# A change to a kernel

A Trainium2 kernel in raw Bass. Each change is traced through the code before it is run; then its result is given, and at the end why.

## The inputs

From the reference program:

~~~python
kernel_name = 'mk_adaln_ffn_d2_seqx_r8_5d5998'
~~~

The reference program's inputs, by name, type and shape:

~~~text
x: float32 [64, 32, 512]
itok_B_8_3872: int32 [64]
itok_B_2_6: int32 [64]
L0_cond_log_dt: float32 [32]
L0_cond_C: float32 [32, 64, 2]
L0_cond_log_A_real: float32 [32, 64]
L0_cond_A_imag: float32 [32, 64]
L0_cond_D: float32 [32]
L0_ffn_weight: float32 [512, 512]
L0_ffn_lora_A: float32 [8, 512, 16]
L0_ffn_lora_B: float32 [8, 16, 512]
L0_ffn_gw1: float32 [32, 512]
L0_ffn_gb1: float32 [32]
L0_ffn_ln_gamma: float32 [32]
L0_ffn_ln_beta: float32 [32]
L0_ffn_gw2: float32 [8, 32]
L0_ffn_gb2: float32 [8]
L1_cond_W_gate: float32 [1376, 512]
L1_cond_W_up: float32 [1376, 512]
L1_cond_W_down: float32 [512, 1376]
L1_cond_A_gate: float32 [1, 16, 16, 512]
L1_cond_B_gate: float32 [1, 16, 1376, 16]
L1_cond_A_up: float32 [1, 16, 16, 512]
L1_cond_B_up: float32 [1, 16, 1376, 16]
L1_cond_A_down: float32 [1, 16, 16, 1376]
L1_cond_B_down: float32 [1, 16, 512, 16]
L1_ffn_gate_w: float32 [16, 512]
L1_ffn_w_gate_up: float32 [16, 256, 512]
L1_ffn_w_down: float32 [16, 512, 128]
L1_ffn_shared_w_gate_up: float32 [1024, 512]
L1_ffn_shared_w_down: float32 [512, 512]
~~~

## The kernel

This version passes the check below. Parts that the changes do not touch are left out, as marked.

~~~python
import concourse.bass as bass
from concourse import mybir
from contextlib import ExitStack
F32 = mybir.dt.float32
F32R = mybir.dt.float32r
I32 = mybir.dt.int32
U32 = mybir.dt.uint32
ALU = mybir.AluOpType
ACT = mybir.ActivationFunctionType
AX_X = mybir.AxisListType.X
P = 128
B, H, D = 64, 32, 512
N = B * H
DC = D // P
NS = 64
RL, QL = 32, D // 32
NT, TW = N // 512, 512
NJ = N // P
BT = TW // H
E0, R0, G0 = 8, 16, 32
# ... lines 21 to 25 left out
E1, I1, S1 = 16, 128, 512
SC = S1 // P
NB = -(-((2 * N + E1 * (P - 1)) // P) // 4) * 4
# ... lines 29 to 38 left out
MAGIC = 12582912.0
# ... lines 40 to 42 left out
def conditioned_blocks(nc, x_heads, s4_par, s4_d, lens, adapters, w0, gw1, gb1_d, lng_d, lnb_d,
                       gw2, gb2_d, w_la, w_st, w_bd, w_sh, gw_d, w_eg, w_ed, out):
    ctx = ExitStack()
    with ctx:
        def sem(name):
            return ctx.enter_context(nc.semaphore(name))
        base = -(-nc.sbuf_base // 32) * 32
        ctx.enter_context(nc.sbuf_tensor("arena", [P, 206 * 256], F32))
        def at(name, kb, cols, dt=F32):
            return nc.alloc_sbuf_tensor_at(name, [P, cols], dt, offset=base + int(kb * 1024))
        bank = [ctx.enter_context(nc.psum_tensor(f"bank{i}", [P, 512], F32)) for i in range(8)]
        ident = at("ident", 0, P)
        ones = at("ones", 0.5, P)
        before = at("before", 1, P)
# ... lines 57 to 59 left out
        slot_u = at("slot_u", 3.25, 2 * NJ, U32)
        gate1 = at("gate1", 3.375, 2 * NJ)
        blk_e = at("blk_e", 3.5, NB, I32)
        tok_id = at("tok_id", 3.75, NJ, U32)
        slot_tok = at("slot_tok", 3.875, NB, U32)
        gwT = at("gwT", 4.25, DC * E1)
        gw1T = at("gw1T", 4.5, DC * G0)
        gb1 = at("gb1", 5, G0)
        lng = at("lng", 5.125, G0)
        lnb = at("lnb", 5.25, G0)
        gb2 = at("gb2", 5.375, E0)
# ... lines 71 to 78 stand in the diff
        y_lo = at("y_lo", 80, DC * TW, F32R)
        toep = at("toep", 88, 2 * CH * D)
# ... lines 81 to 86 left out
        kx = at("kx", 147, 2 * H, I32)
        len_i = at("len_i", 147.25, B, I32)
        ad_i = at("ad_i", 147.5, B, I32)
# ... lines 90 to 93 left out
        a_int = at("a_int", 148.375, AC, I32)
# ... lines 95 to 106 left out
        d_pad = at("d_pad", 185, H * RL)
        d_row = at("d_row", 189, H)
# ... lines 109 to 114 stand in the diff
        rs = at("rs", 146, 8 * NJ)
        ga = at("ga", 146.5, NJ * E0)
        mv = at("mv", 147, NJ * 8)
        mi = at("mi", 147.5, NJ * 8, U32)
        i2 = at("i2", 148, 2 * NJ)
        oh = at("oh", 148.125, 2 * NJ * E0)
        wk = at("wk", 149.125, 2 * NJ * E0)
        cn = at("cn", 150.125, 2 * E0)
        w_te = at("w_te", 150.25, NJ * E0)
        w_exp = at("w_exp", 190, NJ * E0 * R0)
        wT = at("wT", 152, N)
# ... lines 126 to 130 left out
        x1T = at("x1T", 174, NT * DC * TW)
        cT = at("cT", 8, NT * DC * TW)
# ... lines 133 to 152 left out
        sw_hi = at("sw_hi", 70, 2 * SH_W, F32R)
        sw_lo = at("sw_lo", 82, 2 * SH_W, F32R)
# ... lines 155 to 160 stand in the diff
        j2 = at("j2", 172, 2 * NJ)
        dl = at("dl", 172.125, 2 * NJ)
        oh1 = at("oh1", 172.5, 2 * NJ * E1)
        ohs = at("ohs", 174.5, NJ * E1)
        sc_a = at("sc_a", 175.5, NJ * E1)
        sc_b = at("sc_b", 176.5, NJ * E1)
        pos1 = at("pos1", 177.5, NJ * E1)
# ... lines 168 to 174 stand in the diff
        c_tok = at("c_tok", 190, 4 * D)
        xg = at("xg", 40, 4 * D)
# ... lines 177 to 185 left out
        x1_dram = nc.dram_tensor("x1_dram", (N, D), F32, kind="Internal").ap()
        c_dram = nc.dram_tensor("c_dram", (N, D), F32, kind="Internal").ap()
        y_dram = nc.dram_tensor("y_dram", (NB * P, D), F32, kind="Internal").ap()
        st_dram = nc.dram_tensor("st_dram", (NB * P, 1), U32, kind="Internal").ap()
# ... lines 190 to 227 left out
        const_done = sem("const_done")
        conv_done = sem("conv_done")
# ... lines 230 to 235 stand in the diff
        h_norm = sem("h_norm")
        hT_ready = sem("hT_ready")
# ... lines 238 to 243 left out
        w_ready = sem("w_ready")
        wexp_done = sem("wexp_done")
# ... lines 246 to 276 left out
        acthi_done = sem("acthi_done")
        act_split = sem("act_split")
# ... lines 279 to 292 stand in the diff
        sw_hi_done = sem("sw_hi_done")
        sw_split = sem("sw_split")
# ... lines 295 to 325 left out
        def over_lags(col, n):
# ... lines 327 to 332 stand in the diff
                   sup_ready: 1, ssilu_done: 1, sprod_done: 1, base_done: 4, sw_split: 4,
# ... lines 334 to 337 left out
        def _(sp):
# ... lines 339 to 342 left out
            sp.dma_start(gw1T[:, :], gw1).then_inc(small_in, 16)
            sp.dma_start(gwT[:, :], gw_d).then_inc(small_in, 16)
# ... lines 345 to 349 left out
            for i in range(4):
                sp.dma_start(gw2bd[G0 * i:G0 * (i + 1), E0 * i:E0 * (i + 1)], gw2).then_inc(small_in, 16)
            sp.dma_start(kpad[:, D:KPW], zeros[0:H, :]).then_inc(kpad_out, 16)
            sp.dma_start(st_dram.rearrange("(p b) o -> p (b o)", p=P), zeros[:, 0:NB].bitcast(U32)).then_inc(list_zero, 16)
# ... lines 354 to 363 left out
            sp.wait_ge(wT_evac, NT)
            sp.dma_start(la_raw[:, :], w_la).then_inc(la_in, 16)
            sp.dma_start(bd_raw[:, :], w_bd).then_inc(bd_in, 16)
            sp.wait_ge(x1_ready, 4 * NT)
# ... lines 368 to 372 left out
            sp.wait_ge(st_used, NT * FC + 2)
            with sp.Fori(0, NT // 2) as it:
                for s in range(2 * SC):
# ... lines 376 to 378 left out
                    if s % SC == 2:
                        sp.wait_ge(csplit, it * 2 * DC + (s // SC + 1) * DC)
                        sp.dma_start(cT[:, bass.ds((it * 2 + s // SC) * (DC * TW), DC * TW)]
# ... lines 382 to 384 left out
            with sp.Fori(0, NB // 4) as it:
# ... lines 386 to 394 left out
        def _(pool):
# ... lines 396 to 400 left out
            def link(ins):
# ... lines 402 to 407 stand in the diff
            g.iota(a_int[:, :], pattern=[[P, AC]], base=0, channel_multiplier=1).then_inc(iota_done, 1)
# ... lines 409 to 415 left out
            link(g.affine_select(out=d_row[0:QL, :], in_=d_row[0:QL, :], compare_op=ALU.is_ge, fill=0.0, base=1 - QL,
# ... lines 417 to 425 left out
            link(g.memset(ident[:, :], 0.0))
            link(g.affine_select(out=ident[:, :], in_=ident[:, :], compare_op=ALU.not_equal, fill=1.0, base=0,
# ... lines 428 to 431 left out
            link(g.iota(e_iota[:, :], pattern=[[1, E1]], base=0, channel_multiplier=0, **allow))
# ... lines 433 to 450 stand in the diff
            for q in c_out:
# ... lines 452 to 455 left out
            for b in range(NB):
                if b >= 4:
                    pool.wait_ge(xgT_ready, b - 3)
                g.indirect_dma_start(out=xg[:, (b % 4) * D:(b % 4 + 1) * D], out_offset=None, in_=c_dram,
                                     in_offset=bass.IndirectOffsetOnAxis(slot_tok[:, b:b + 1], 0),
                                     bounds_check=N - 1).then_inc(xg_in[b % 4], 16)
            for q in y_out:
                pool.wait_ge(q, 16 * (NB // 4 + 1))
            for j in range(NJ):
# ... lines 465 to 467 left out
                g.indirect_dma_start(out=y1[:, u * D:(u + 1) * D], out_offset=None, in_=y_dram,
                                     in_offset=bass.IndirectOffsetOnAxis(slot_u[:, j:j + 1], 0),
                                     bounds_check=NB * P - 1).then_inc(y1_in[u], 16)
                if j >= 4:
                    pool.wait_ge(fma2_done, j - 3)
                g.indirect_dma_start(out=y2[:, u * D:(u + 1) * D], out_offset=None, in_=y_dram,
                                     in_offset=bass.IndirectOffsetOnAxis(slot_u[:, NJ + j:NJ + j + 1], 0),
                                     bounds_check=NB * P - 1).then_inc(y2_in[u], 16)
        @block.scalar
        def _(act):
# ... lines 478 to 482 left out
            a.activation(smv(TANH), smv(AR), ACT.Tanh, scale=0.5).then_inc(tanh_done, 1)
            act.wait_ge(ang_ready, 1)
            a.activation(sn[:, :], ang[:, :], ACT.Sin).then_inc(sin_done, 1)
            a.activation(sh[:, :], ang[:, FW:AW], ACT.Sin, scale=0.5).then_inc(sin_done, 1)
# ... lines 487 to 489 left out
            a.copy(w0_hi[:, :], w0_raw[:, :]).then_inc(w0_hi_done, 1)
            def split_y(t):
                act.wait_ge(y_used, t + 1)
                for c in range(DC):
                    a.copy(y_hi[:, c * TW:(c + 1) * TW], yT[:, bass.ds(t * TW + c * N, TW)]).then_inc(yhi_done, 1)
            act.wait_ge(conv_free, 2 * NG + 4)
            split_y(0)
            act.wait_ge(var_done, 1)
# ... lines 498 to 503 stand in the diff
            def finish_tile(t):
                act.wait_ge(tf_done, t + 2)
                a.copy(t_hi[:, :], t_f[:, :]).then_inc(thi_done, 1)
                if t is not NT - 1:
                    split_y(t + 1)
                else:
                    act.wait_ge(la_in, 16)
                    a.copy(la_hi[:, :], la_raw[:, :]).then_inc(la_hi_done, 1)
                    act.wait_ge(bd_in, 16)
                    a.copy(bd_hi[:, :], bd_raw[:, :]).then_inc(bd_hi_done, 1)
                for m in range(DC):
                    act.wait_ge(x1t_done, t * 4 + (m + 5))
                    a.copy(x1T[:, bass.ds(t * (DC * TW) + m * TW, TW)], x1_t[:, m * TW:(m + 1) * TW]).then_inc(x1t_copied, 1)
                for s in range(4):
                    act.wait_ge(x1tok_ready, t * 4 + (s + 2))
                    act.wait_ge(x1_out[s], t * 16 + 16)
                    a.copy(x1_tok[:, s * D:(s + 1) * D], bank[s % 2][:, :]).then_inc(x1tok_evac, 1)
                    act.wait_ge(x1tok_evac, t * 4 + (s + 3))
                    act.dma_start(x1_dram[bass.ds(t * TW + s * P, P), :], x1_tok[:, s * D:(s + 1) * D]).then_inc(x1_out[s], 16)
            with act.Fori(0, NT - 1) as t:
                finish_tile(t)
            finish_tile(NT - 1)
            def down_lora_hi(it, u):
                for q in range(AC):
                    act.wait_ge(taf_done, it * (2 * LQ) + (LQ * u + 2 * AC + q + 1))
                    a.copy(td_hi[:, q * TW:(q + 1) * TW], ta_f[:, :]).then_inc(tahi_done, 1)
            def evac_c(it, u):
                for m in range(DC):
                    act.wait_ge(c_ready, it * (2 * DC) + (u * DC + m + 1))
                    a.copy(cT[:, bass.ds((it * 2 + u) * (DC * TW) + m * TW, TW)], bank[m][:, :]).then_inc(c_evac, 1)
            def split_x(t):
                for c in range(DC):
                    a.copy(x_hi[:, c * TW:(c + 1) * TW], x1T[:, bass.ds(t * (DC * TW) + c * TW, TW)]).then_inc(xhi_done, 1)
            def hi_gate_up(it, s):
# ... lines 538 to 540 left out
                a.copy(st_hi[:, b * ST_W:b * ST_W + GU], st_raw[:, b * ST_W:b * ST_W + GU]).then_inc(st_hi_done, 1)
            with act.Fori(0, NT // 2) as it:
                for u in range(2):
# ... lines 544 to 551 left out
                    for q in range(2 * AC):
                        act.wait_ge(taf_done, it * (2 * LQ) + (LQ * u + q + 1))
                        a.copy(ta_hi[:, q * TW:(q + 1) * TW], ta_f[:, :]).then_inc(tahi_done, 1)
                    for f in range(FC):
# ... lines 556 to 558 left out
                        a.copy(st_hi[:, b * ST_W + GU:(b + 1) * ST_W],
# ... lines 560 to 566 left out
                        a.copy(act_hi[:, b * TW:(b + 1) * TW], prod_s[:, :]).then_inc(acthi_done, 1)
                down_lora_hi(it, 1)
# ... lines 569 to 582 stand in the diff
                act.wait_ge(sup_ready, it * (2 * SC) + max(s, 1))
                a.copy(sw_hi[:, b * SH_W:b * SH_W + SGU], sw_raw[:, b * SH_W:b * SH_W + SGU]).then_inc(sw_hi_done, 1)
            with act.Fori(0, NT // 2) as it:
                shared_hi_gate_up(it, 0)
                for u in range(2):
                    t = it * 2 + u
                    act.wait_ge(sup_ready, it * (2 * SC) + (u * SC + 1))
                    for c in range(DC):
                        a.copy(x_hi[:, c * TW:(c + 1) * TW], cT[:, bass.ds(t * (DC * TW) + c * TW, TW)]).then_inc(chi_done, 1)
                    for i in range(SC):
# ... lines 593 to 597 left out
                        a.copy(sw_hi[:, b * SH_W + SGU:(b + 1) * SH_W],
# ... lines 599 to 602 left out
                        a.copy(act_hi[:, b * TW:(b + 1) * TW], prod_s[:, :]).then_inc(sacthi_done, 1)
            def evac_x(b4, u, k):
                act.wait_ge(xgT_ready, b4 + (u + 1))
                a.copy(xgT[:, (u % 4) * D:(u % 4 + 1) * D], bank[u % 2][:, :]).then_inc(xgT_evac, 1)
# ... lines 607 to 622 left out
        def _(dve):
            v = nc.vector
            count = [0]
            def link(ins):
                count[0] += 1
                ins.then_inc(dve_step, 1)
                dve.wait_ge(dve_step, count[0])
# ... lines 630 to 707 left out
            link(v.tensor_scalar(a_int[:, :], a_int[:, :], 4, None, ALU.logical_shift_right))
# ... lines 709 to 717 left out
            v.tensor_tensor(w0_lo[:, :], w0_raw[:, :], w0_hi[:, :].bitcast(F32), ALU.subtract).then_inc(w0_split, 1)
            mask_h = mask_len[:, :].rearrange("p (m b) -> p m b", m=DC).unsqueeze(1).broadcast_to([P, 2, DC, B])
            y_heads = yT[:, :].rearrange("p (m b h) -> p h m b", m=DC, b=B)
# ... lines 721 to 727 left out
            def split_y(t):
                for c in range(DC):
                    cs = slice(c * TW, (c + 1) * TW)
# ... lines 731 to 743 stand in the diff
            link(v.tensor_reduce(rsv(MU), h3(hh[:, :]), AX_X, ALU.add))
            link(v.tensor_scalar(rsv(MU), rsv(MU), 1.0 / G0, None, ALU.mult))
            link(v.tensor_tensor(h3(hh[:, :]), h3(hh[:, :]), over_k(rsv(MU), G0), ALU.subtract))
            link(v.tensor_tensor(hq[:, :], hh[:, :], hh[:, :], ALU.mult))
            link(v.tensor_reduce(rsv(VAR), h3(hq[:, :]), AX_X, ALU.add))
            v.tensor_scalar(rsv(VAR), rsv(VAR), 1.0 / G0, 1e-5, ALU.mult, ALU.add).then_inc(var_done, 1)
# ... lines 750 to 755 left out
            link(v.tensor_tensor(h3(hh[:, :]), h3(hh[:, :]), over_k(rsv(RC), G0), ALU.mult))
            link(v.tensor_tensor(h3(hh[:, :]), h3(hh[:, :]), over_j(lng[:, :]), ALU.mult))
            link(v.tensor_tensor(h3(hh[:, :]), h3(hh[:, :]), over_j(lnb[:, :]), ALU.add))
# ... lines 759 to 762 left out
            link(v.tensor_tensor(h3(ga[:, :]), h3(bank[2][:, 0:NJ * E0]), over_j(gb2[:, :]), ALU.add))
            for j in range(NJ):
                last = v.max(mv[:, 8 * j:8 * j + 8], ga[:, E0 * j:E0 * j + E0])
            link(last)
            for j in range(NJ):
                last = v.max_index(mi[:, 8 * j:8 * j + 8], mv[:, 8 * j:8 * j + 8], ga[:, E0 * j:E0 * j + E0])
# ... lines 769 to 772 left out
            v.tensor_tensor(rsv(DL), mv3[:, 0, :], mv3[:, 1, :], ALU.subtract).then_inc(dl_ready, 1)
            v.tensor_tensor(oh[:, :].rearrange("p (x e) -> p x e", e=E0),
                            i2[:, :].unsqueeze(2).broadcast_to([P, 2 * NJ, E0]),
                            e_iota[:, 0:E0].unsqueeze(1).broadcast_to([P, 2 * NJ, E0]), ALU.is_equal).then_inc(oh_ready, 1)
# ... lines 777 to 780 left out
            link(v.tensor_tensor(wk[:, :].rearrange("p (x e) -> p x e", e=E0), oh[:, :].rearrange("p (x e) -> p x e", e=E0),
                                 i2[:, :].unsqueeze(2).broadcast_to([P, 2 * NJ, E0]), ALU.mult))
            dve.wait_ge(cnt_ready, 1)
            link(v.tensor_reduce(cn[:, :].rearrange("p (k e) -> p k e", k=2),
                                 bank[2][:, NJ * E0:3 * NJ * E0].rearrange("p (k j e) -> p k e j", k=2, j=NJ), AX_X, ALU.add))
            link(v.tensor_scalar(cn[:, :], cn[:, :], float(CAP0), 1.0 / R0, ALU.is_le, ALU.mult))
            for k in range(2):
# ... lines 788 to 793 stand in the diff
                v.tensor_tensor(t_f[:, :], bank[3][:, :], wT[:, bass.ds(t * TW, TW)], ALU.mult).then_inc(tf_done, 1)
                dve.wait_ge(thi_done, t + 1)
                v.tensor_tensor(t_lo[:, :], t_f[:, :], t_hi[:, :].bitcast(F32), ALU.subtract).then_inc(tsplit, 1)
                if t is not NT - 1:
                    split_y(t + 1)
                else:
                    dve.wait_ge(la_hi_done, 1)
                    v.tensor_tensor(la_lo[:, :], la_raw[:, :], la_hi[:, :].bitcast(F32), ALU.subtract).then_inc(la_split, 1)
                    dve.wait_ge(bd_hi_done, 1)
                    v.tensor_tensor(bd_lo[:, :], bd_raw[:, :], bd_hi[:, :].bitcast(F32), ALU.subtract).then_inc(bd_split, 1)
                dve.wait_ge(x1tok_ready, t * 4 + 1)
                for m in range(DC):
                    dve.wait_ge(x1_ready, t * DC + (m + 1))
                    dve.wait_ge(x1t_copied, t * DC + (m + 1))
                    v.tensor_tensor(x1_t[:, m * TW:(m + 1) * TW].rearrange("p (b g h) -> p b g h", g=NG, h=CH),
                                    bank[4 + m][:, :].rearrange("p (b g h) -> p b g h", g=NG, h=CH),
                                    xh[:, :, m, :, bass.ds(t * BT, BT)].rearrange("p g h b -> p b g h"),
                                    ALU.add).then_inc(x1t_done, 1)
            dve.wait_ge(wT_evac, NT)
            with dve.Fori(0, NT - 1) as t:
                finish_tile(t)
            finish_tile(NT - 1)
            def mask_lora(it, u, q, src):
                m = mask_ad[:, bass.ds(it * (2 * BT) + ((q % AC) * B + u * BT), BT)]
                v.tensor_tensor(ta_f[:, :].rearrange("p (b h) -> p b h", b=BT), src[:, :].rearrange("p (b h) -> p b h", b=BT),
                                m.unsqueeze(2).broadcast_to([P, BT, H]), ALU.mult).then_inc(taf_done, 1)
            def lora_lo(it, u, q, dst, hi_part):
                dve.wait_ge(tahi_done, it * (2 * LQ) + (LQ * u + q + 1))
                v.tensor_tensor(dst, ta_f[:, :], hi_part.bitcast(F32), ALU.subtract).then_inc(ta_split, 1)
# ... lines 823 to 828 left out
            def lo_part(it, s, part, w):
# ... lines 830 to 833 left out
                v.tensor_tensor(st_lo[:, sl], st_raw[:, sl], st_hi[:, sl].bitcast(F32), ALU.subtract).then_inc(st_split, 1)
            TA_BANK = [bank[4], bank[5], bank[0], bank[1]]
            with dve.Fori(0, NT // 2) as it:
                for u in range(2):
                    t = it * 2 + u
                    for c in range(DC):
                        cs = slice(c * TW, (c + 1) * TW)
                        dve.wait_ge(xhi_done, t * DC + (c + 1))
                        v.tensor_tensor(x_lo[:, cs], x1T[:, bass.ds(t * (DC * TW) + c * TW, TW)], x_hi[:, cs].bitcast(F32),
                                        ALU.subtract).then_inc(xsplit, 1)
                    if u == 0:
                        for q in x1_out:
                            dve.wait_ge(q, 16 * NT + 16)
# ... lines 847 to 853 left out
                    for f in range(FC):
# ... lines 855 to 863 left out
                        v.tensor_tensor(act_lo[:, b * TW:(b + 1) * TW], prod_s[:, :], act_hi[:, b * TW:(b + 1) * TW].bitcast(F32),
# ... lines 865 to 872 stand in the diff
            for j in range(NJ):
                last = v.max_index(mi1[:, 8 * j:8 * j + 8], mv1[:, 8 * j:8 * j + 8], lgt[:, E1 * j:E1 * j + E1])
# ... lines 875 to 877 left out
            link(v.tensor_tensor(oh1[:, :].rearrange("p (x e) -> p x e", e=E1),
                                 j2[:, :].unsqueeze(2).broadcast_to([P, 2 * NJ, E1]),
                                 e_iota[:, :].unsqueeze(1).broadcast_to([P, 2 * NJ, E1]), ALU.is_equal))
# ... lines 881 to 929 stand in the diff
                dve.wait_ge(sw_hi_done, it * (4 * SC) + (2 * s + part + 1))
                v.tensor_tensor(sw_lo[:, sl], sw_raw[:, sl], sw_hi[:, sl].bitcast(F32), ALU.subtract).then_inc(sw_split, 1)
            def shared_base(it, u, r):
# ... lines 933 to 935 left out
                row = cT[:, bass.ds(j * D + r * D, D)]
                v.tensor_tensor(row, bank[r][:, :], row, ALU.add).then_inc(base_done, 1)
            with dve.Fori(0, NT // 2) as it:
                shared_lo(it, 0, 0)
                for u in range(2):
                    t = it * 2 + u
                    for c in range(DC):
                        cs = slice(c * TW, (c + 1) * TW)
                        dve.wait_ge(chi_done, t * DC + (c + 1))
                        v.tensor_tensor(x_lo[:, cs], cT[:, bass.ds(t * (DC * TW) + c * TW, TW)], x_hi[:, cs].bitcast(F32),
                                        ALU.subtract).then_inc(csplit, 1)
# ... lines 947 to 949 left out
                    for i in range(SC):
# ... lines 951 to 959 left out
                        v.tensor_tensor(act_lo[:, b * TW:(b + 1) * TW], prod_s[:, :], act_hi[:, b * TW:(b + 1) * TW].bitcast(F32),
                                        ALU.subtract).then_inc(sact_split, 1)
# ... lines 962 to 984 left out
            for j in range(NJ):
# ... lines 986 to 990 left out
                v.scalar_tensor_tensor(out=fin[:, us], in0=y1[:, us], scalar=gate1[:, j:j + 1],
                                       in1=cT[:, j * D:(j + 1) * D], op0=ALU.mult, op1=ALU.add).then_inc(fma1_done, 1)
# ... lines 993 to 997 left out
        def _(pe):
            mm = nc.tensor.matmul
            def split3(o, w_hi, w_lo, x_hi_, x_lo_, start, stop):
                mm(o, w_hi, x_hi_, start=start, stop=False)
                mm(o, w_hi, x_lo_, start=False, stop=False)
                return mm(o, w_lo, x_hi_, start=False, stop=stop)
            pe.wait_ge(table_done, 2)
            for h in range(H):
                i, c = h // (H // 2), (h % (H // 2)) * RL
                last = mm(bank[i][0:QL, c:c + RL], coarse[:, h * QL:(h + 1) * QL], fine_t[:, h * RL:(h + 1) * RL],
# ... lines 1008 to 1013 left out
            with pe.Fori(0, NG // 2) as it:
                for u in range(2):
                    pe.wait_ge(toep_in[u], it * 16 + 16)
                    for pr in range(2):
                        pe.wait_ge(conv_free, it * 4 + (2 * u + pr + 1))
                        for h2 in range(2):
                            hh_ = 2 * pr + h2
                            for d in range(DC):
                                i0 = (u * CH + hh_) * D + D - P * (d + 1)
                                last = mm(bank[2 * u + pr][:, h2 * DC * B + d * B:(h2 + 1) * DC * B],
                                          toep[:, i0:i0 + P], x5[:, bass.ds(it * 2 + u, 1), 0:DC - d, hh_, :],
                                          start=(d == 0), stop=(d == DC - 1), skip_group_check=True)
# ... lines 1026 to 1040 stand in the diff
                    pe.wait_ge(ysplit, t * DC + (c + 1))
# ... lines 1042 to 1047 stand in the diff
                        cs = slice(c * TW, (c + 1) * TW)
# ... lines 1049 to 1059 stand in the diff
                    for m in range(DC):
                        last = nc.tensor.transpose(bank[s % 2][:, m * P:(m + 1) * P],
# ... lines 1062 to 1069 stand in the diff
            last.then_inc(hT_ready, 1)
            pe.wait_ge(hT_evac, 1)
            for i in range(4):
                last = mm(bank[2][:, 4 * E0 * i:4 * E0 * (i + 1)], hT[:, i * P:(i + 1) * P], gw2bd[:, :], start=True, stop=True)
# ... lines 1074 to 1080 stand in the diff
                last = nc.tensor.transpose(bank[(j // 4) % 3][:, (j % 4) * P:(j % 4 + 1) * P],
                                           w_exp[:, j * P:(j + 1) * P], ident[:, :])
                if j % 4 == 3:
# ... lines 1084 to 1092 stand in the diff
                t = it * 2 + u
                for q in range(2 * AC):
                    if q >= 2:
                        pe.wait_ge(c_evac, t * DC + (q - 1))
# ... lines 1097 to 1104 left out
            def gate_or_up(it, s, which):
                b = s % 2
                u = s // FC
                for c in range(DC + AC):
                    w0c = b * ST_W + which * GA_W + c * P
# ... lines 1110 to 1113 left out
                    else:
                        q = which * AC + c - DC
# ... lines 1116 to 1121 left out
            def down(it, s):
# ... lines 1123 to 1133 left out
                for m in range(DC):
                    if f == 0 and m >= 2:
                        pe.wait_ge(c_evac, (it * 2 + u) * DC + (m + 1))
# ... lines 1137 to 1140 left out
            with pe.Fori(0, NT // 2) as it:
# ... lines 1142 to 1160 left out
                            last = split3(bank[m][:, :], bd_hi[:, bs], bd_lo[:, bs], td_hi[:, ts], td_lo[:, ts], False, q == AC - 1)
                        last.then_inc(c_ready, 1)
# ... lines 1163 to 1179 stand in the diff
            mm(bank[7][:, NJ * E1:2 * NJ * E1], ones[:, :], ohs[:, :], start=True, stop=True).then_inc(pos_ready, 1)
            pe.wait_ge(ctok_evac, NJ)
            def shared_down(it, s):
# ... lines 1183 to 1187 left out
                for r in range(4):
# ... lines 1189 to 1191 left out
                    mm(bank[r][:, :], act_hi[:, xs], sw_hi[:, ws], start=(i == 0), stop=False)
                    mm(bank[r][:, :], act_hi[:, xs], sw_lo[:, ws], start=False, stop=False)
                    last = mm(bank[r][:, :], act_lo[:, xs], sw_hi[:, ws], start=False, stop=(i == SC - 1))
                    if i == SC - 1:
                        last.then_inc(base_ready, 1)
            with pe.Fori(0, NT // 2) as it:
# ... lines 1198 to 1218 left out
            pe.wait_ge(blk_ready, 1)
# ... lines 1220 to 1237 left out
            def turn_h(b4, u):
# ... lines 1239 to 1241 left out
                nc.tensor.transpose(bank[4][:, 0:P], eh[:, q * I1:(q + 1) * I1], ident[:, :]).then_inc(ehT_ready, 1)
# ... lines 1243 to 1323 left out
~~~

## The check

Each version is built for the chip and then run in the instruction-level simulator with its race detector on. The run must end, and the outputs must be finite and agree with the reference within bounds. A version can fail by a data race, a semaphore race, a deadlock, NaN or inf, wrong values, a read of memory that it has not written, or a refusal by the build. The simulator fills memory that was never written with NaN and refuses most reads of bytes that still belong to an earlier tile.

## Change 1, to the kernel above

~~~diff
--- before.py
+++ after.py
@@ -71,8 +71,7 @@
         gw2bd = at("gw2bd", 5.5, 4 * E0)
         b_iota = at("b_iota", 5.75, NB)
         list_u = at("list_u", 6, 2 * NJ, U32)
-        slot_b = at("slot_b", 6.125, 2 * NJ, U32)
-        slot_bf = at("slot_bf", 6.25, 2 * NJ)
+        slot_b = at("slot_b", 6.125, 2 * NJ)
         xT = at("xT", 8, NG * DC * CH * B)
         yT = at("yT", 40, DC * N)
         y_hi = at("y_hi", 72, DC * TW, F32R)
@@ -109,6 +108,7 @@
         fine_t = at("fine_t", 190.25, FW)
         zeros = at("zeros", 189.25, P)
         phase = at("phase", 189.75, 2)
+        hf = at("hf", 152, N)
         hh = at("hh", 140, NJ * G0)
         hq = at("hq", 142, NJ * G0)
         hT = at("hT", 144, 4 * P)
@@ -155,6 +155,7 @@
         sw_raw = at("sw_raw", 94, 2 * SH_W)
         eg = at("eg", 106, E1 * DC * 2 * I1)
         ed = at("ed", 170, E1 * D)
+        lf = at("lf", 198, N)
         lgt = at("lgt", 170, NJ * E1)
         mv1 = at("mv1", 171, NJ * 8)
         mi1 = at("mi1", 171.5, NJ * 8, U32)
@@ -168,7 +169,6 @@
         tot1 = at("tot1", 178.5, NJ * E1)
         ohp = at("ohp", 179.5, 2 * NJ * E1)
         nbk = at("nbk", 181.5, 8 * E1)
-        nbi = at("nbi", 182, E1, I32)
         bcmp = at("bcmp", 182.25, NB * E1)
         ebf = at("ebf", 185.5, NB)
         slf = at("slf", 185.75, 2 * NJ)
@@ -230,6 +230,8 @@
         conv_free = sem("conv_free")
         w0_split = sem("w0_split")
         w0_hi_done = sem("w0_hi_done")
+        hf_ready = sem("hf_ready")
+        hf_evac = sem("hf_evac")
         h_ready = sem("h_ready")
         var_done = sem("var_done")
         sqrt_done = sem("sqrt_done")
@@ -279,14 +281,16 @@
         td_ready = sem("td_ready")
         c_ready = sem("c_ready")
         c_evac = sem("c_evac")
+        lf_ready = sem("lf_ready")
+        lf_evac = sem("lf_evac")
         lgt_ready = sem("lgt_ready")
         ctok_ready = sem("ctok_ready")
         ctok_evac = sem("ctok_evac")
         ohs_ready = sem("ohs_ready")
         pos_ready = sem("pos_ready")
+        pos_evac = sem("pos_evac")
         dl1_ready = sem("dl1_ready")
         th1_ready = sem("th1_ready")
-        slots_ready = sem("slots_ready")
         blk_ready = sem("blk_ready")
         chi_done = sem("chi_done")
         csplit = sem("csplit")
@@ -327,6 +331,17 @@
             return col.unsqueeze(2).broadcast_to([P, H, n])
         def over_heads(col):
             return col.unsqueeze(1).broadcast_to([P, H, col.shape[1]])
+        def h3(tile):
+            return tile.rearrange("p (j k) -> p j k", j=NJ)
+        def over_k(col, k):
+            return col.unsqueeze(2).broadcast_to([P, NJ, k])
+        def over_j(row):
+            return row.unsqueeze(1).broadcast_to([P, NJ, row.shape[1]])
+        def repeat_weights(copy, half):
+            n = NJ * E0 // 2
+            return copy(w_exp[:, half * n * R0:(half + 1) * n * R0].rearrange("p (j r) -> p j r", r=R0),
+                        w_te[:, half * n:(half + 1) * n].unsqueeze(2).broadcast_to([P, n, R0]))
+        h_bank = [bank[0], bank[1], bank[2], bank[7]]
         GU, SGU = 2 * GA_W, 2 * DC * P
         CREDITS = {conv_free: 4, conv_done: 4, y_used: 1, tf_done: 1, x1t_done: 4, x1t_copied: 4, x1tok_ready: 1,
                    x1tok_evac: 2, up_ready: 1, silu_done: 1, prod_done: 1, c_evac: 4, st_split: 4, st_used: 2,
@@ -402,6 +417,12 @@
                 count[0] += 1
                 ins.then_inc(pool_step, 1)
                 pool.wait_ge(pool_step, count[0])
+            def fold(t, total):
+                w = E1 // 2
+                while w > 1:
+                    link(g.tensor_tensor(t[:, :, 0:w], t[:, :, 0:w], t[:, :, w:2 * w], ALU.add))
+                    w //= 2
+                link(g.tensor_tensor(total, t[:, :, 0], t[:, :, 1], ALU.add))
             g.iota(r_iota[:, :], pattern=[[-1, RL]], base=RL - 1, channel_multiplier=0, **allow).then_inc(iota_done, 1)
             g.iota(q_iota[:, :], pattern=[[-RL, QL]], base=RL * (QL - 1), channel_multiplier=0, **allow).then_inc(iota_done, 1)
             g.iota(l_iota[:, :], pattern=[[P, DC]], base=P - 1, channel_multiplier=-1, **allow).then_inc(iota_done, 1)
@@ -433,18 +454,58 @@
             link(g.iota(b_iota[:, :], pattern=[[1, NB]], base=0, channel_multiplier=0, **allow))
             link(g.iota(tok_id[:, :], pattern=[[P, NJ]], base=0, channel_multiplier=1))
             pool.sem_inc(const_done, 1)
-            pool.wait_ge(w_ready, 1)
-            g.tensor_copy(w_exp[:, :].rearrange("p (j r) -> p j r", r=R0),
-                          w_te[:, :].unsqueeze(2).broadcast_to([P, NJ * E0, R0])).then_inc(wexp_done, 1)
             pool.wait_ge(c_ready, 4 * NT)
             g.dma_start(eg[:, :], w_eg).then_inc(eg_in, 16)
-            pool.wait_ge(slots_ready, 1)
+            pool.wait_ge(pos_evac, 2)
+            src, dst = tot1, sc_a
+            for d in (1, 2, 4, 8):
+                w = d * E1
+                g.tensor_copy(dst[:, 0:w], src[:, 0:w])
+                link(g.tensor_tensor(dst[:, w:], src[:, w:], src[:, 0:NJ * E1 - w], ALU.add))
+                src, dst = dst, (sc_b if dst is sc_a else sc_a)
+            incl = src
+            link(g.tensor_tensor(pos1[:, :], pos1[:, :], incl[:, :], ALU.add))
+            link(g.tensor_tensor(pos1[:, :], pos1[:, :], tot1[:, :], ALU.subtract))
+            cntv = incl[:, (NJ - 1) * E1:NJ * E1]
+            nb = [nbk[:, i * E1:(i + 1) * E1] for i in range(8)]
+            link(g.tensor_scalar(nb[0], cntv, (P - 1) / 2, 1.0 / P, ALU.add, ALU.mult))
+            link(g.tensor_scalar(nb[0], nb[0], MAGIC, None, ALU.add))
+            link(g.tensor_scalar(nb[0], nb[0], -MAGIC, None, ALU.add))
+            si = 0
+            for i, d in enumerate((1, 2, 4, 8)):
+                g.tensor_copy(nb[i + 1][:, 0:d], nb[si][:, 0:d])
+                link(g.tensor_tensor(nb[i + 1][:, d:], nb[si][:, d:], nb[si][:, 0:E1 - d], ALU.add))
+                si = i + 1
+            link(g.tensor_tensor(nb[5], nb[4], nb[0], ALU.subtract))
+            link(g.tensor_scalar(nb[5], nb[5], float(P), None, ALU.mult))
+            link(g.tensor_tensor(h3(pos1[:, :]), h3(pos1[:, :]), over_j(nb[5]), ALU.add))
+            for k in range(2):
+                link(g.tensor_tensor(ohp[:, k * NJ * E1:(k + 1) * NJ * E1], oh1[:, k * NJ * E1:(k + 1) * NJ * E1],
+                                     pos1[:, :], ALU.mult))
+            fold(ohp[:, :].rearrange("p (x e) -> p x e", e=E1), slf[:, :])
+            link(g.tensor_copy(slot_u[:, :], slf[:, :]))
+            link(g.tensor_scalar(slot_b[:, :], slf[:, :], -(P - 1) / 2, 1.0 / P, ALU.add, ALU.mult))
+            link(g.tensor_scalar(slot_b[:, :], slot_b[:, :], MAGIC, None, ALU.add))
+            link(g.tensor_scalar(slot_b[:, :], slot_b[:, :], -MAGIC, -float(P * NB - 1), ALU.add, ALU.mult))
+            link(g.tensor_scalar(slf[:, :], slf[:, :], float(NB), None, ALU.mult))
+            link(g.tensor_tensor(slf[:, :], slf[:, :], slot_b[:, :], ALU.add))
+            link(g.tensor_copy(list_u[:, :], slf[:, :]))
             pool.wait_ge(list_zero, 16)
             for k in range(2):
                 for j in range(NJ):
                     g.indirect_dma_start(out=st_dram, out_offset=bass.IndirectOffsetOnAxis(list_u[:, k * NJ + j:k * NJ + j + 1], 0),
                                          in_=tok_id[:, j:j + 1], in_offset=None,
                                          bounds_check=NB * P - 1).then_inc(list_out, 16)
+            link(g.tensor_tensor(bcmp[:, :].rearrange("p (b e) -> p b e", e=E1),
+                                 b_iota[:, :].unsqueeze(2).broadcast_to([P, NB, E1]),
+                                 nb[4].unsqueeze(1).broadcast_to([P, NB, E1]), ALU.subtract))
+            link(g.tensor_scalar(bcmp[:, :], bcmp[:, :], 1.0, 0.0, ALU.add, ALU.max))
+            link(g.tensor_scalar(bcmp[:, :], bcmp[:, :], 1.0, None, ALU.min))
+            fold(bcmp[:, :].rearrange("p (b e) -> p b e", e=E1), ebf[:, :])
+            link(g.tensor_scalar(blk_e[:, :], ebf[:, :], float(E1 - 1), None, ALU.min))
+            pool.wait_ge(th1_ready, 1)
+            link(g.tensor_scalar(gate1[:, 0:NJ], dl[:, NJ:2 * NJ], 0.5, 0.5, ALU.mult, ALU.add))
+            g.tensor_scalar(gate1[:, NJ:2 * NJ], dl[:, NJ:2 * NJ], -0.5, 0.5, ALU.mult, ALU.add).then_inc(blk_ready, 1)
             pool.wait_ge(list_out, 32 * NJ)
             g.dma_start(slot_tok[:, :], st_dram.rearrange("(p b) o -> p (b o)", p=P)).then_inc(list_in, 16)
             pool.wait_ge(blk_ready, 1)
@@ -498,6 +559,8 @@
             a.activation(rsv(SD), rsv(VAR), ACT.Sqrt).then_inc(sqrt_done, 1)
             act.wait_ge(dl_ready, 1)
             a.activation(rsv(TH), rsv(DL), ACT.Tanh, scale=0.5).then_inc(th_ready, 1)
+            act.wait_ge(w_ready, 1)
+            repeat_weights(a.copy, 1).then_inc(wexp_done, 1)
             for i in range(NT):
                 act.wait_ge(wT_ready, i + 1)
                 a.copy(wT[:, i * TW:(i + 1) * TW], bank[i % 3][:, :]).then_inc(wT_evac, 1)
@@ -569,14 +632,18 @@
                 evac_c(it, 1)
             for j in range(NJ):
                 u = j % 4
+                if j == 9:
+                    act.wait_ge(dl1_ready, 1)
+                    a.activation(dl[:, NJ:2 * NJ], dl[:, 0:NJ], ACT.Tanh, scale=0.5).then_inc(th1_ready, 1)
                 act.wait_ge(ctok_ready, j + 1)
                 if j >= 4:
                     act.wait_ge(c_out[u], 16 * (j // 4))
-                a.copy(c_tok[:, u * D:(u + 1) * D], bank[j % 6][:, :]).then_inc(ctok_evac, 1)
+                a.copy(c_tok[:, u * D:(u + 1) * D], bank[1 + j % 3][:, :]).then_inc(ctok_evac, 1)
                 act.wait_ge(ctok_evac, j + 1)
                 act.dma_start(c_dram[j * P:(j + 1) * P, :], c_tok[:, u * D:(u + 1) * D]).then_inc(c_out[u], 16)
-            act.wait_ge(dl1_ready, 1)
-            a.activation(dl[:, NJ:2 * NJ], dl[:, 0:NJ], ACT.Tanh, scale=0.5).then_inc(th1_ready, 1)
+            for which, dst in ((0, pos1), (1, tot1)):
+                act.wait_ge(pos_ready, 2)
+                a.copy(dst[:, :], bank[7][:, which * NJ * E1:(which + 1) * NJ * E1]).then_inc(pos_evac, 1)
             def shared_hi_gate_up(it, s):
                 b = s % 2
                 act.wait_ge(sw_in[b], it * (16 * SC) + 16 * (s // 2 + 1))
@@ -731,13 +798,11 @@
                     dve.wait_ge(yhi_done, t * DC + (c + 1))
                     v.tensor_tensor(y_lo[:, cs], yT[:, bass.ds(t * TW + c * N, TW)], y_hi[:, cs].bitcast(F32),
                                     ALU.subtract).then_inc(ysplit, 1)
-            split_y(0)
-            def h3(tile):
-                return tile.rearrange("p (j k) -> p j k", j=NJ)
-            def over_k(col, k):
-                return col.unsqueeze(2).broadcast_to([P, NJ, k])
-            def over_j(row):
-                return row.unsqueeze(1).broadcast_to([P, NJ, row.shape[1]])
+            for t in range(NT):
+                dve.wait_ge(hf_ready, t + 1)
+                v.tensor_copy(hf[0:G0, t * TW:(t + 1) * TW], h_bank[t][0:G0, :]).then_inc(hf_evac, 1)
+                if t == 0:
+                    split_y(0)
             dve.wait_ge(small_in, 16 * SMALL_LOADS)
             dve.wait_ge(h_ready, 1)
             link(v.tensor_tensor(h3(hh[:, :]), h3(bank[0][:, :]), over_j(gb1[:, :]), ALU.add))
@@ -788,6 +853,8 @@
                 wk_k = h3(wk[:, k * NJ * E0:(k + 1) * NJ * E0])
                 link(v.tensor_tensor(wk_k, wk_k, over_j(cn[:, k * E0:(k + 1) * E0]), ALU.mult))
             v.tensor_tensor(w_te[:, :], wk[:, 0:NJ * E0], wk[:, NJ * E0:2 * NJ * E0], ALU.add).then_inc(w_ready, 1)
+            dve.wait_ge(w_ready, 1)
+            repeat_weights(v.tensor_copy, 0).then_inc(wexp_done, 1)
             xh = xT[:, :].rearrange("p (g c h b) -> p g c h b", g=NG, c=DC, h=CH)
             def finish_tile(t):
                 dve.wait_ge(t_ready, t + 1)
@@ -865,8 +932,11 @@
                                         ALU.subtract).then_inc(act_split, 1)
                         dve.wait_ge(act_split, it * (2 * FC) + (s + 1))
                 down_lora(it, 1)
+            for t in range(NT):
+                dve.wait_ge(lf_ready, t + 1)
+                v.tensor_copy(lf[0:E1, t * TW:(t + 1) * TW], bank[4 + t][0:E1, :]).then_inc(lf_evac, 1)
             dve.wait_ge(lgt_ready, 1)
-            link(v.tensor_copy(lgt[:, :], bank[6][:, 0:NJ * E1]))
+            link(v.tensor_copy(lgt[:, :], bank[0][:, 0:NJ * E1]))
             for j in range(NJ):
                 last = v.max(mv1[:, 8 * j:8 * j + 8], lgt[:, E1 * j:E1 * j + E1])
             link(last)
@@ -881,49 +951,6 @@
             v.tensor_tensor(ohs[:, :], oh1[:, 0:NJ * E1], oh1[:, NJ * E1:2 * NJ * E1], ALU.add).then_inc(ohs_ready, 1)
             mv4 = mv1[:, :].rearrange("p (j k) -> p k j", k=8)
             v.tensor_tensor(dl[:, 0:NJ], mv4[:, 0, :], mv4[:, 1, :], ALU.subtract).then_inc(dl1_ready, 1)
-            dve.wait_ge(pos_ready, 2)
-            v.tensor_copy(pos1[:, :], bank[7][:, 0:NJ * E1])
-            link(v.tensor_copy(tot1[:, :], bank[7][:, NJ * E1:2 * NJ * E1]))
-            src, dst = tot1, sc_a
-            for d in (1, 2, 4, 8):
-                w = d * E1
-                v.tensor_copy(dst[:, 0:w], src[:, 0:w])
-                link(v.tensor_tensor(dst[:, w:], src[:, w:], src[:, 0:NJ * E1 - w], ALU.add))
-                src, dst = dst, (sc_b if dst is sc_a else sc_a)
-            incl = src
-            link(v.tensor_tensor(pos1[:, :], pos1[:, :], incl[:, :], ALU.add))
-            link(v.tensor_tensor(pos1[:, :], pos1[:, :], tot1[:, :], ALU.subtract))
-            cntv = incl[:, (NJ - 1) * E1:NJ * E1]
-            link(v.tensor_scalar(nbi[:, :], cntv, float(P - 1), None, ALU.add))
-            link(v.tensor_scalar(nbi[:, :], nbi[:, :], 7, None, ALU.logical_shift_right))
-            nb = [nbk[:, i * E1:(i + 1) * E1] for i in range(8)]
-            link(v.tensor_copy(nb[0], nbi[:, :]))
-            si = 0
-            for i, d in enumerate((1, 2, 4, 8)):
-                v.tensor_copy(nb[i + 1][:, 0:d], nb[si][:, 0:d])
-                link(v.tensor_tensor(nb[i + 1][:, d:], nb[si][:, d:], nb[si][:, 0:E1 - d], ALU.add))
-                si = i + 1
-            link(v.tensor_tensor(nb[5], nb[4], nb[0], ALU.subtract))
-            link(v.tensor_scalar(nb[5], nb[5], float(P), None, ALU.mult))
-            link(v.tensor_tensor(h3(pos1[:, :]), h3(pos1[:, :]), over_j(nb[5]), ALU.add))
-            for k in range(2):
-                link(v.tensor_tensor(ohp[:, k * NJ * E1:(k + 1) * NJ * E1], oh1[:, k * NJ * E1:(k + 1) * NJ * E1],
-                                     pos1[:, :], ALU.mult))
-            link(v.tensor_reduce(slf[:, :], ohp[:, :].rearrange("p (x e) -> p x e", e=E1), AX_X, ALU.add))
-            link(v.tensor_copy(slot_u[:, :], slf[:, :]))
-            link(v.tensor_scalar(slot_b[:, :], slot_u[:, :], 7, None, ALU.logical_shift_right))
-            link(v.tensor_copy(slot_bf[:, :], slot_b[:, :]))
-            link(v.tensor_scalar(slf[:, :], slf[:, :], float(NB), None, ALU.mult))
-            v.scalar_tensor_tensor(out=list_u[:, :], in0=slot_bf[:, :], scalar=-float(P * NB - 1), in1=slf[:, :],
-                                   op0=ALU.mult, op1=ALU.add).then_inc(slots_ready, 1)
-            link(v.tensor_tensor(bcmp[:, :].rearrange("p (b e) -> p b e", e=E1),
-                                 b_iota[:, :].unsqueeze(2).broadcast_to([P, NB, E1]),
-                                 nb[4].unsqueeze(1).broadcast_to([P, NB, E1]), ALU.is_ge))
-            link(v.tensor_reduce(ebf[:, :], bcmp[:, :].rearrange("p (b e) -> p b e", e=E1), AX_X, ALU.add))
-            link(v.tensor_scalar(blk_e[:, :], ebf[:, :], float(E1 - 1), None, ALU.min))
-            dve.wait_ge(th1_ready, 1)
-            v.tensor_scalar(gate1[:, 0:NJ], dl[:, NJ:2 * NJ], 0.5, 0.5, ALU.mult, ALU.add)
-            v.tensor_scalar(gate1[:, NJ:2 * NJ], dl[:, NJ:2 * NJ], -0.5, 0.5, ALU.mult, ALU.add).then_inc(blk_ready, 1)
             def shared_lo(it, s, part):
                 b = s % 2
                 sl = slice(b * SH_W, b * SH_W + SGU) if part == 0 else slice(b * SH_W + SGU, (b + 1) * SH_W)
@@ -1026,15 +1053,15 @@
                         last.then_inc(conv_done, 1)
             pe.wait_ge(conv_free, 2 * NG + 4)
             pe.wait_ge(small_in, 16 * SMALL_LOADS)
-            for j in range(NJ):
+            for t in range(NT):
                 for m in range(DC):
-                    last = mm(bank[0][:, G0 * j:G0 * (j + 1)], yT[:, m * N + j * P:m * N + (j + 1) * P],
-                              gw1T[:, m * G0:(m + 1) * G0], start=(m == 0), stop=(m == DC - 1))
-            last.then_inc(h_ready, 1)
+                    last = mm(h_bank[t][0:G0, :], gw1T[:, m * G0:(m + 1) * G0], yT[:, m * N + t * TW:m * N + (t + 1) * TW],
+                              start=(m == 0), stop=(m == DC - 1))
+                last.then_inc(hf_ready, 1)
             def w0m(part, c, m):
                 return part[:, c * D + m * P:c * D + (m + 1) * P]
             A0, B0 = DC * D, DC * D + DC * P
-            def start_tile(t):
+            def lora_a0(t):
                 pe.wait_ge(tf_done, t + 1)
                 for c in range(DC):
                     cs = slice(c * TW, (c + 1) * TW)
@@ -1042,6 +1069,7 @@
                     last = split3(bank[3][:, :], w0_hi[:, A0 + c * P:A0 + (c + 1) * P], w0_lo[:, A0 + c * P:A0 + (c + 1) * P],
                                   y_hi[:, cs], y_lo[:, cs], c == 0, c == DC - 1)
                 last.then_inc(t_ready, 1)
+            def main_product(t):
                 for m in range(DC):
                     pe.wait_ge(x1t_done, t * DC + (m + 1))
                     for c in range(DC):
@@ -1049,11 +1077,12 @@
                         last = split3(bank[4 + m][:, :], w0m(w0_hi, c, m), w0m(w0_lo, c, m), y_hi[:, cs], y_lo[:, cs],
                                       c == 0, False)
                 last.then_inc(y_used, 1)
-            def finish_tile(t):
+            def lora_b0(t):
                 pe.wait_ge(tsplit, t + 1)
                 for m in range(DC):
                     split3(bank[4 + m][:, :], w0_hi[:, B0 + m * P:B0 + (m + 1) * P], w0_lo[:, B0 + m * P:B0 + (m + 1) * P],
                            t_hi[:, :], t_lo[:, :], False, True).then_inc(x1_ready, 1)
+            def turn_x1(t):
                 pe.wait_ge(x1t_done, t * DC + (DC + 4))
                 for s in range(4):
                     pe.wait_ge(x1tok_evac, t * 4 + (s + 1))
@@ -1062,8 +1091,14 @@
                                                    x1_t[:, m * TW + s * P:m * TW + (s + 1) * P], ident[:, :])
                     last.then_inc(x1tok_ready, 1)
             pe.wait_ge(w0_split, 1)
-            start_tile(0)
+            lora_a0(0)
             pe.wait_ge(const_done, 4)
+            for j in range(NJ):
+                pe.wait_ge(hf_evac, j // 4 + 1)
+                last = nc.tensor.transpose(bank[0][:, G0 * j:G0 * (j + 1)], hf[0:G0, j * P:(j + 1) * P], ident[0:G0, 0:G0])
+            last.then_inc(h_ready, 1)
+            pe.wait_ge(hf_evac, NT)
+            main_product(0)
             pe.wait_ge(h_norm, 1)
             for i in range(4):
                 last = nc.tensor.transpose(bank[1][:, i * P:(i + 1) * P], hh[:, i * P:(i + 1) * P], ident[:, :])
@@ -1074,7 +1109,7 @@
             last.then_inc(g_ready, 1)
             pe.wait_ge(oh_ready, 1)
             mm(bank[2][:, NJ * E0:3 * NJ * E0], ones[:, :], oh[:, :], start=True, stop=True).then_inc(cnt_ready, 1)
-            pe.wait_ge(wexp_done, 1)
+            pe.wait_ge(wexp_done, 2)
             for j in range(NJ):
                 if j == 12:
                     pe.wait_ge(wT_evac, 1)
@@ -1084,9 +1119,12 @@
                     last.then_inc(wT_ready, 1)
             pe.wait_ge(wT_evac, NT)
             with pe.Fori(0, NT - 1) as t:
-                finish_tile(t)
-                start_tile(t + 1)
-            finish_tile(NT - 1)
+                lora_b0(t)
+                lora_a0(t + 1)
+                turn_x1(t)
+                main_product(t + 1)
+            lora_b0(NT - 1)
+            turn_x1(NT - 1)
             pe.wait_ge(la_split, 1)
             pe.wait_ge(x1tok_evac, 4 * NT + 2)
             def lora_a(it, u):
@@ -1163,17 +1201,22 @@
             def c_at(j, m):
                 o = (j // 4) * DC * TW + m * TW + (j % 4) * P
                 return cT[:, o:o + P]
-            pe.wait_ge(c_evac, NT * DC + 4)
+            for t in range(NT):
+                for m in range(DC):
+                    pe.wait_ge(c_evac, t * DC + (m + 5))
+                    last = mm(bank[4 + t][0:E1, :], gwT[:, m * E1:(m + 1) * E1], cT[:, (t * DC + m) * TW:(t * DC + m + 1) * TW],
+                              start=(m == 0), stop=(m == DC - 1))
+                last.then_inc(lf_ready, 1)
             for j in range(NJ):
+                if j == 4:
+                    for i in range(NJ):
+                        pe.wait_ge(lf_evac, i // 4 + 1)
+                        last = nc.tensor.transpose(bank[0][:, E1 * i:E1 * (i + 1)], lf[0:E1, i * P:(i + 1) * P], ident[0:E1, 0:E1])
+                    last.then_inc(lgt_ready, 1)
+                if j >= 3:
+                    pe.wait_ge(ctok_evac, j - 2)
                 for m in range(DC):
-                    last = mm(bank[6][:, E1 * j:E1 * (j + 1)], c_at(j, m), gwT[:, m * E1:(m + 1) * E1],
-                              start=(m == 0), stop=(m == DC - 1))
-            last.then_inc(lgt_ready, 1)
-            for j in range(NJ):
-                if j >= 6:
-                    pe.wait_ge(ctok_evac, j - 5)
-                for m in range(DC):
-                    last = nc.tensor.transpose(bank[j % 6][:, m * P:(m + 1) * P], c_at(j, m), ident[:, :])
+                    last = nc.tensor.transpose(bank[1 + j % 3][:, m * P:(m + 1) * P], c_at(j, m), ident[:, :])
                 last.then_inc(ctok_ready, 1)
             pe.wait_ge(ohs_ready, 1)
             mm(bank[7][:, 0:NJ * E1], before[:, :], ohs[:, :], start=True, stop=True).then_inc(pos_ready, 1)
~~~

### Trace

Step 1. Hunks in order.
- Layout: `slot_b` becomes fp32, `slot_bf` and `nbi` go, `hf` at 152 KB and `lf` at 198 KB arrive (8 KB each).
- Semaphores: `hf_ready`, `hf_evac`, `lf_ready`, `lf_evac`, `pos_evac` in; `slots_ready` out.
- `h3`, `over_k`, `over_j`, `repeat_weights` and `h_bank` (banks 0, 1, 2, 7) move to block scope.
- Pool: `fold`; it drops the `w_exp` copy and takes over the slot, block and gate arithmetic.
- ACT: half of `w_exp`, tanh at j == 9, ctok banks `1 + j % 3`, and `pos1`/`tot1` evacuation.
- DVE: evacuates `hf` and `lf`, makes half of `w_exp`, reads `lgt` from bank 0, loses the slot block.
- PE: wide gate products plus small transposes; `start_tile`/`finish_tile` are split in four and reordered.

Step 2. Space. N = 2048 fp32 is 8192 B. `lf` spans 198 to 206 KB and the arena is 206*256*4 B = 206 KB: it ends exactly at the limit. `hf` spans 152 to 160 KB, the bytes of `wT`. `slot_b` keeps 32*4 = 128 B.

Step 3. Who else holds `lf` bytes? `x1T` (174 to 206): tile 3 sits at 198 to 206. Its last readers are ACT `split_x` and DVE `x_lo`, the latter behind `xhi_done`; DVE writes `lf` after both. `c_tok` ends at 198. `ed` (170 to 202) overlaps. Its load is in left-out lines; the printed `blk_ready` wait on Pool precedes the gather loop, and `blk_ready` follows the `lf` reads through `lgt_ready`, `ohs_ready`, `pos_ready`, `pos_evac`. The load already had to stay behind `lgt` and `c_tok`. Other names at 152 to 160 during the table phase are not printed.

Step 4. First gate, PE. `h_bank[t][0:G0, :]` has M = 32 and N = 512, exactly one bank. `yT[:, m*N + t*TW ...]` matches the "(m b h)" layout. Banks 0 to 2 were convolution banks, freed by `conv_free >= 2*NG + 4`. DVE copies `h_bank[t]` after `hf_ready >= t+1`. The transposes of j wait `hf_evac >= j//4 + 1`: j = 0 needs 1, so bank 0 is already read; j = 15 needs 4. Each output is [128, 32], 16*32 = 512 columns; input [32,128] and identity `ident[0:G0, 0:G0]` agree. `const_done` precedes them. Bank 7 is also `4 + m` for m = 3; can `main_product(0)` overwrite it unread? `pe.wait_ge(hf_evac, NT)` answers that.

Step 5. Cycle at the start? DVE at t = 0 runs `split_y(0)`, which needs `yhi_done`; ACT gives that after `conv_free` and the `y_used` credit. PE has already issued all four `hf_ready` before `lora_a0(0)` waits `ysplit`. Nothing circular. `hf` is read before `h_ready`, while `wT` is written after `wT_ready`, later on PE.

Step 6. `w_exp`: n = 64, so half 0 covers columns 0 to 1023 and half 1 covers 1024 to 2047. ACT and DVE both wait `w_ready`; PE waits `wexp_done >= 2`, which needs both increments. Both engines may read `w_te` together.

Step 7. Tile loop, t = 0. `lora_b0(0)` waits `tsplit >= 1`. `lora_a0(1)` waits `tf_done >= 2` (one credit), so bank 3 is read, and `ysplit` to 8. DVE performs `split_y(1)` before its x1 part, and ACT's `split_y(1)` needs `y_used >= 2`: credit plus `main_product(0)`. Present. `turn_x1(0)` waits `x1t_done >= 8` (4 credits + 4). `main_product(1)` waits 5 to 8. For t = 1, DVE needs `x1tok_ready >= 5`, which is credit plus the four of `turn_x1(0)`, issued after `lora_a0(1)`; that one needs only DVE work ahead of the wait. The last trip, t = 2, issues `main_product(3)`, then `lora_b0(3)` and `turn_x1(3)`. Could `t_hi` be overwritten early? Tile 1's `t_f` follows `t_ready` 2, issued after `lora_b0(0)`, and matmuls complete in program order by the Trainium skill's TensorE page. No overwrite.

Step 8. Second gate. PE waits `c_evac >= t*4 + m + 5`: 4 credits plus evacuation t*4+m+1, exactly the tile read. The last wait is 20, so banks 0 to 3 are empty. Banks 4 to 7 held lora and gate/up results; those waits are in partly left-out lines, but the down product's inputs derive from them. The transposes use banks 1 to 3: j = 3 waits `ctok_evac >= 1`, j = 4 waits 2, j = 15 waits 13, each one reuse distance of three. At j = 4 the `lgt` transposes fill 16*16 = 256 columns of bank 0, with `lf_evac` 1 to 4 awaited.

Step 9. ACT at j == 9 waits `dl1_ready`. That needs `lgt_ready`, sent once PE passes the j = 3 wait (`ctok_evac >= 1`), well before ACT stops. No deadlock. Bank 7 is rewritten for positions after `lf_evac >= 4`.

Step 10. Who clears bank 7 before the shared phase, now that ACT reads it? ACT's later `sw_hi` and `chi_done` work comes after both copies on a strict FIFO, and DVE's splits wait for it. The PE waits on those splits are left out but were needed for the operands. Bank 0's `lgt` read precedes `ohs_ready`, which PE awaits.

Step 11. Pool operands. `pos_evac >= 2` implies `pos1`, `tot1` and, through `ohs_ready`, `oh1`. All operands are SBUF, so the no-PSUM rule holds. The unlinked `g.tensor_copy(dst[:, 0:w] ...)` precedes a linked `tensor_tensor`. Is the copy complete at the link? The Trainium skill's GPSIMD page warns that instruction N+1 may start on one core before another finishes N. Here each core handles its own partitions in FIFO, and the link waits for all eight to finish the second instruction, hence the first.

Step 12. Arithmetic. Count 0: 63.5/128 = 0.496 rounds to 0; 1 gives 0.504, so 1; 128 gives 1.496, so 1; 129 gives 2. This equals ceil(count/128). MAGIC is added in its own instruction and stored as fp32. Slot 127 gives 63.5/128, so 0; slot 128 gives 1: floor. List index is 48*slot - 6143*b = b + 48*p, as before, exact below 2^24. `fold` goes 8, 4, 2, then columns 0 + 1: sixteen terms. b - nb + 1 clamped to [0,1] equals is_ge on integers. The prefix ends in `sc_b`; `nb[4]` is inclusive and `nb[0]` survives.

Step 13. Removed DVE block: its waits were `pos_ready` and `th1_ready`; ACT and Pool hold them now. `gate1` is written by Pool and read by DVE in the final sums; the wait just ahead is left out, but `y1` comes from a DMA issued on Pool after its `blk_ready` wait. `slot_u` and `list_u` are linked before Pool's DMAs. Pool now runs beside the shared phase; printed shared buffers lie at 8 to 106 KB, its scratch at 172 to 186 KB, apart from `list_u` and `slot_b` at 6 KB. Positions of `prod_s` and its kin are not printed.

Step 14. No fault is found on the printed lines. The riskiest accesses are bank 7 as `h_bank[3]`, closed by `pe.wait_ge(hf_evac, NT)`, and Pool's concurrent scratch use, opened by `pool.wait_ge(pos_evac, 2)` and ended by `blk_ready`. The residual risk is an unseen alias or a consumer that leaned on DVE order. The forecast is a pass.

Verdict before the run: it passes the check (chance of passing: 82 in 100).

### Result

The version passed the check.

## Why change 1 passed

A near version failed with a data race:

~~~text
PsumBankConflict: PSUM bank conflict (core 0): Activation READ(bank7) and the earlier PE WRITE(bank7) both use PSUM bank 7, partitions 0-31, and nothing orders them: the earlier instruction is PE instruction #3395 and engine Activation is only synchronized with PE instructions through #3394.
Prior Instruction I-5911 :  PE Matmult out=[dt.float32@bank7_set+256:[[512, 128], [1, 256]]] in=[dt.float32@ohs_157_set:[[256, 128], [1, 256]], dt.float32@ones_50_set:[[128, 128], [1, 128]]] start_tensor_calc=True stop_tensor_calc=True tile_size=(128, 128) tile_position=(0, 0)  update:S[pos_ready]++1
[cut]
~~~

From that version to this one (the hunks that bear on the fault; 10 others are left out):

~~~diff
--- before.py
+++ after.py
@@ -632,9 +639,9 @@
                 if j >= 4:
                     act.wait_ge(c_out[u], 16 * (j // 4))
-                a.copy(c_tok[:, u * D:(u + 1) * D], bank[j % 6][:, :]).then_inc(ctok_evac, 1)
+                a.copy(c_tok[:, u * D:(u + 1) * D], bank[1 + j % 3][:, :]).then_inc(ctok_evac, 1)
                 act.wait_ge(ctok_evac, j + 1)
                 act.dma_start(c_dram[j * P:(j + 1) * P, :], c_tok[:, u * D:(u + 1) * D]).then_inc(c_out[u], 16)
             for which, dst in ((0, pos1), (1, tot1)):
-                act.wait_ge(pos_ready, which + 1)
+                act.wait_ge(pos_ready, 2)
                 a.copy(dst[:, :], bank[7][:, which * NJ * E1:(which + 1) * NJ * E1]).then_inc(pos_evac, 1)
             def shared_hi_gate_up(it, s):
~~~

The easiest place to break is bank 7 at the position counts. PE issues two matmuls there: `before` into columns 0 to 255, then `ones` into 256 to 511. Each increments `pos_ready`. ACT copies the halves out in two trips, and both wait `act.wait_ge(pos_ready, 2)`, so neither read starts before both writes have completed.

The near version had `act.wait_ge(pos_ready, which + 1)`. Its first copy waited for 1, enough for its own columns but not for the bank. The message names I-5911, the `ones` matmul writing `bank7_set+256`, as PE #3395, with ACT synchronized only through #3394. The Activation read is likely the trip with `which` = 0, since the trip with `which` = 1 already waited for 2.

The deciding rule is in the message and the Trainium skill's PSUM page: two engines must be ordered by bank and 32-partition quadrant, even at disjoint columns. That page reports a collision error and mostly wrong read data on trn2; this pair on a chip is not run.

The other new sharing of bank 7, as `h_bank[3]`, is closed by `pe.wait_ge(hf_evac, NT)` before `main_product(0)`. As `bank[4 + t]` at t = 3 it is closed by the `lf_evac` waits, which reach 4 before the position matmuls.

The trace in hindsight. The forecast was right. No single step decided it: step 4 closes `h_bank[3]`, but the place where the near version broke was not tested. Step 13 says of the waits "ACT and Pool hold them now", and step 11 starts from `pos_evac >= 2`. Neither checks that the first ACT copy needs `pos_ready` at 2 while the second matmul writes the same bank.

Step 1 is false in "`repeat_weights` and `h_bank` (banks 0, 1, 2, 7) move to block scope": both are new; only `h3`, `over_k` and `over_j` move.

Steps 3, 8, 10 and 13 rest partly on left-out lines: the `ed` load, the lora and gate/up waits, the PE waits on splits, and the place of `prod_s`. The pass settles these doubts for the simulator's check only.

To carry over. When the evacuation of a PSUM bank moves to another engine and is split into column ranges, check that the first read waits for the last matmul into that bank and 32-partition quadrant, or that the later matmuls wait for that read, and not only that it waits for the matmul that filled its own columns.
